# Attention gather-sum phase rewritten as an unrolled pipeline of four-step groups, with rows split into float32r high and low halves for the segment-sum matmuls

A Trainium2 kernel in raw Bass, reviewed for correctness before it was run.

## The reference

~~~python
import numpy as np
import jax
import jax.numpy as jnp
def _softmax(x, axis=-1):
    return jax.nn.softmax(x, axis=axis)
def _gelu(x):
    return jax.nn.gelu(x, approximate=True)
def _silu(x):
    return jax.nn.silu(x)
def _sigmoid(x):
    return jax.nn.sigmoid(x)
def _layernorm(x, axis=-1, eps=1e-05):
    m = jnp.mean(x, axis=axis, keepdims=True)
    v = jnp.var(x, axis=axis, keepdims=True)
    return (x - m) / jnp.sqrt(v + eps)
def _scatter_add(tgt, idx, src, axis=0):
    return tgt.at[idx].add(src)
def _segment_sum(src, seg, n):
    return jax.ops.segment_sum(src, seg, n)
kernel_name = 'mk_gnn_resnorm_d4_gnn_r8_c5eed4'
def setup_inputs(seed: int=0):
    np.random.seed(seed)
    _w = jnp.asarray
    def _rec_inputs():
        import jax
        import jax.numpy as jnp
        _gk = jax.random.key(seed)
        x = -8.776e-05 + 1 * jax.random.normal(jax.random.fold_in(_gk, 1), (6250, 256), jnp.float32)
        src = jax.random.randint(jax.random.fold_in(_gk, 2), (100000,), 0, 6250, jnp.int32)
        dst = jax.random.randint(jax.random.fold_in(_gk, 3), (100000,), 0, 6250, jnp.int32)
        _o = jnp.argsort(dst, stable=True)
        src = src[_o]
        dst = dst[_o]
        edge_attr_3 = -1.09012e-05 + 0.99985 * jax.random.normal(jax.random.fold_in(_gk, 12), (100000, 3), jnp.float32)
        edge_type_16 = jax.random.randint(jax.random.fold_in(_gk, 14), (100000,), 0, 16, jnp.int32)
        edge_type_20 = jax.random.randint(jax.random.fold_in(_gk, 15), (100000,), 0, 20, jnp.int32)
        edge_type_32 = jax.random.randint(jax.random.fold_in(_gk, 16), (100000,), 0, 32, jnp.int32)
        edge_weight1 = jax.random.uniform(jax.random.fold_in(_gk, 17), (100000, 1), jnp.float32, 0.0, 0.999998)
        return (x, src, dst, edge_attr_3, edge_type_16, edge_type_20, edge_type_32, edge_weight1)
    x, src, dst, edge_attr_3, edge_type_16, edge_type_20, edge_type_32, edge_weight1 = _rec_inputs()
    def _L0_gnn_setup():
        import jax, jax.numpy as jnp
        import numpy as np
        N_NODES = 2500
        N_EDGES = 40000
        IN_DIM = 256
        OUT_DIM = 256
        NUM_RELS = 32
        NUM_BASES = 8
        key = jax.random.key(seed)
        k1, k2, k3, k4, k5, k6, k7 = jax.random.split(key, 7)
        h = jax.random.normal(k1, (N_NODES, IN_DIM), dtype=jnp.float32)
        src = jax.random.randint(k2, (N_EDGES,), 0, N_NODES, dtype=jnp.int32)
        dst = jax.random.randint(k3, (N_EDGES,), 0, N_NODES, dtype=jnp.int32)
        rel_type = jax.random.randint(k4, (N_EDGES,), 0, NUM_RELS, dtype=jnp.int32)
        norm = jax.random.uniform(k5, (N_EDGES, 1), dtype=jnp.float32)
        scale_w = np.sqrt(2.0) * np.sqrt(6.0 / (IN_DIM + OUT_DIM))
        bases = jax.random.uniform(k6, (NUM_BASES, IN_DIM, OUT_DIM), dtype=jnp.float32, minval=-scale_w, maxval=scale_w)
        scale_c = np.sqrt(2.0) * np.sqrt(6.0 / (NUM_RELS + NUM_BASES))
        w_comp = jax.random.uniform(k7, (NUM_RELS, NUM_BASES), dtype=jnp.float32, minval=-scale_c, maxval=scale_c)
        return {'h': h, 'src': src, 'dst': dst, 'rel_type': rel_type, 'norm': norm, 'bases': bases, 'w_comp': w_comp}
    _L0_gnn_all = _L0_gnn_setup()
    _L0_gnn_in = {k: v for k, v in _L0_gnn_all.items() if k in ('bases', 'w_comp')}
    del _L0_gnn_all
    def _L1_gnn_setup():
        import jax, jax.numpy as jnp
        import numpy as np
        N_NODES = 6250
        N_EDGES = 100000
        NUM_RELS = 16
        FEAT = 256
        OUT = 256
        key = jax.random.key(seed)
        ks = jax.random.split(key, 7)
        h = jax.random.normal(ks[0], (N_NODES, FEAT), dtype=jnp.float32)
        norm = jax.random.uniform(ks[1], (N_EDGES, 1), dtype=jnp.float32)
        weight = jax.random.normal(ks[2], (NUM_RELS, FEAT, OUT), dtype=jnp.float32) * 0.05
        gate_weight = jax.random.normal(ks[3], (NUM_RELS, FEAT, 1), dtype=jnp.float32) * 0.05
        src = jax.random.randint(ks[4], (N_EDGES,), 0, N_NODES)
        dst = jax.random.randint(ks[5], (N_EDGES,), 0, N_NODES)
        rel_type = jax.random.randint(ks[6], (N_EDGES,), 0, NUM_RELS)
        return {'h': h, 'norm': norm, 'weight': weight, 'gate_weight': gate_weight, 'src': src, 'dst': dst, 'rel_type': rel_type}
    _L1_gnn_all = _L1_gnn_setup()
    _L1_gnn_in = {k: v for k, v in _L1_gnn_all.items() if k in ('weight', 'gate_weight')}
    del _L1_gnn_all
    def _L2_gnn_setup():
        import jax, jax.numpy as jnp
        import numpy as np
        N = 6250
        E = 50000
        IN = 256
        H = 8
        D = 32
        EF = 3
        key = jax.random.key(seed)
        ks = jax.random.split(key, 8)
        x = jax.random.normal(ks[0], (N, IN), dtype=jnp.float32)
        edge_index = jax.random.randint(ks[1], (2, E), 0, N, dtype=jnp.int64)
        edge_attr = jax.random.normal(ks[2], (E, EF), dtype=jnp.float32)
        W = jax.random.normal(ks[3], (H * D, IN), dtype=jnp.float32) * np.float32(np.sqrt(2.0 / (IN + H * D)))
        a_src = jax.random.normal(ks[4], (H, D), dtype=jnp.float32) * np.float32(np.sqrt(2.0 / (H + D)))
        a_dst = jax.random.normal(ks[5], (H, D), dtype=jnp.float32) * np.float32(np.sqrt(2.0 / (H + D)))
        edge_W = jax.random.normal(ks[6], (H * D, EF), dtype=jnp.float32) * np.float32(np.sqrt(2.0 / (EF + H * D)))
        edge_b = jnp.zeros((H * D,), dtype=jnp.float32)
        bias = jnp.zeros((H * D,), dtype=jnp.float32)
        return {'x': x, 'W': W, 'a_src': a_src, 'a_dst': a_dst, 'edge_W': edge_W, 'edge_b': edge_b, 'bias': bias, 'edge_attr': edge_attr, 'edge_index': edge_index}
    _L2_gnn_all = _L2_gnn_setup()
    _L2_gnn_in = {k: v for k, v in _L2_gnn_all.items() if k in ('W', 'a_src', 'a_dst', 'edge_W', 'edge_b', 'bias')}
    del _L2_gnn_all
    def _L3_gnn_setup():
        import jax, jax.numpy as jnp
        import numpy as np
        N_NODES = 1250
        N_EDGES = 40000
        NUM_RELS = 20
        IN_FEAT = 256
        OUT_FEAT = 256
        key = jax.random.key(seed)
        k1, k2, k3, k4, k5, k6 = jax.random.split(key, 6)
        h = jax.random.normal(k1, (N_NODES, IN_FEAT), dtype=jnp.float32)
        gain = float(np.sqrt(2.0))
        limit = gain * float(np.sqrt(6.0 / (IN_FEAT + OUT_FEAT)))
        weight = jax.random.uniform(k2, (NUM_RELS, IN_FEAT, OUT_FEAT), dtype=jnp.float32, minval=-limit, maxval=limit)
        norm = jax.random.uniform(k3, (N_EDGES, 1), dtype=jnp.float32)
        edge_src = jax.random.randint(k4, (N_EDGES,), 0, N_NODES, dtype=jnp.int32)
        edge_dst = jax.random.randint(k5, (N_EDGES,), 0, N_NODES, dtype=jnp.int32)
        rel_type = jax.random.randint(k6, (N_EDGES,), 0, NUM_RELS, dtype=jnp.int32)
        return {'h': h, 'weight': weight, 'norm': norm, 'edge_src': edge_src, 'edge_dst': edge_dst, 'rel_type': rel_type}
    _L3_gnn_all = _L3_gnn_setup()
    _L3_gnn_in = {k: v for k, v in _L3_gnn_all.items() if k in ('weight',)}
    del _L3_gnn_all
    return {'x': x, 'src': src, 'dst': dst, 'edge_attr_3': edge_attr_3, 'edge_type_16': edge_type_16, 'edge_type_20': edge_type_20, 'edge_type_32': edge_type_32, 'edge_weight1': edge_weight1, 'L0_gnn_bases': _L0_gnn_in['bases'], 'L0_gnn_w_comp': _L0_gnn_in['w_comp'], 'L1_gnn_weight': _L1_gnn_in['weight'], 'L1_gnn_gate_weight': _L1_gnn_in['gate_weight'], 'L2_gnn_W': _L2_gnn_in['W'], 'L2_gnn_a_src': _L2_gnn_in['a_src'], 'L2_gnn_a_dst': _L2_gnn_in['a_dst'], 'L2_gnn_edge_W': _L2_gnn_in['edge_W'], 'L2_gnn_edge_b': _L2_gnn_in['edge_b'], 'L2_gnn_bias': _L2_gnn_in['bias'], 'L3_gnn_weight': _L3_gnn_in['weight']}
def reference(x, src, dst, edge_attr_3, edge_type_16, edge_type_20, edge_type_32, edge_weight1, L0_gnn_bases, L0_gnn_w_comp, L1_gnn_weight, L1_gnn_gate_weight, L2_gnn_W, L2_gnn_a_src, L2_gnn_a_dst, L2_gnn_edge_W, L2_gnn_edge_b, L2_gnn_bias, L3_gnn_weight):
    import jax
    import jax.numpy as jnp
    def _L0_gnn_ref(h, src, dst, rel_type, norm, bases, w_comp):
        import jax, jax.numpy as jnp
        import numpy as np
        N_NODES = 2500
        N_EDGES = 40000
        IN_DIM = 256
        OUT_DIM = 256
        NUM_RELS = 32
        NUM_BASES = 8
        weight = jnp.einsum('rb,bio->rio', w_comp, bases)
        xw = jnp.einsum('ni,rio->nro', h, weight)
        msg = xw[src, rel_type] * norm
        out = jax.ops.segment_sum(msg, dst, num_segments=h.shape[0])
        return jax.nn.relu(out)
    def _L1_gnn_ref(h, norm, weight, gate_weight, src, dst, rel_type):
        import jax, jax.numpy as jnp
        import numpy as np
        N_NODES = 6250
        N_EDGES = 100000
        NUM_RELS = 16
        FEAT = 256
        OUT = 256
        n_nodes = h.shape[0]
        all_msg = jnp.einsum('nf,rfo->rno', h, weight)
        msg = all_msg[rel_type, src] * norm
        all_gate = jnp.einsum('nf,rf->rn', h, gate_weight[..., 0])
        gate = jax.nn.sigmoid(all_gate[rel_type, src])[:, None]
        msg = msg * gate
        agg = jax.ops.segment_sum(msg, dst, num_segments=n_nodes)
        return jax.nn.relu(agg)
    def _L2_gnn_ref(x, W, a_src, a_dst, edge_W, edge_b, bias, edge_attr, edge_index):
        import jax, jax.numpy as jnp
        import numpy as np
        N = 6250
        E = 50000
        IN = 256
        H = 8
        D = 32
        EF = 3
        n = x.shape[0]
        h = (x @ W.T).reshape(n, H, D)
        src, dst = (edge_index[0], edge_index[1])
        h_src = h[src]
        h_dst = h[dst]
        alpha = jnp.einsum('ehd,hd->eh', h_src, a_src) + jnp.einsum('ehd,hd->eh', h_dst, a_dst)
        enc = jax.nn.relu(edge_attr @ edge_W.T + edge_b).reshape(-1, H, D)
        alpha = alpha + jnp.sum(enc * h_dst, axis=-1)
        alpha = jnp.where(alpha >= 0, alpha, 0.2 * alpha)
        amax = jax.ops.segment_max(alpha, dst, num_segments=n)
        ex = jnp.exp(alpha - amax[dst])
        denom = jax.ops.segment_sum(ex, dst, num_segments=n)
        attn = ex / jnp.maximum(denom[dst], 1e-10)
        out = jax.ops.segment_sum(h_src * attn[..., None], dst, num_segments=n)
        return out.reshape(n, H * D) + bias
    def _L3_gnn_ref(h, weight, norm, edge_src, edge_dst, rel_type):
        import jax, jax.numpy as jnp
        import numpy as np
        N_NODES = 1250
        N_EDGES = 40000
        NUM_RELS = 20
        IN_FEAT = 256
        OUT_FEAT = 256
        h_all = jnp.einsum('ni,rio->nro', h, weight)
        msg = h_all[edge_src, rel_type] * norm
        agg = jax.ops.segment_sum(msg, edge_dst, num_segments=h.shape[0])
        return jax.nn.relu(agg)
    edge_index = jnp.stack([src, dst])
    x = _layernorm(x + _L0_gnn_ref(x, src, dst, edge_type_32, edge_weight1, L0_gnn_bases, L0_gnn_w_comp), axis=-1)
    x = _layernorm(x + _L1_gnn_ref(x, edge_weight1, L1_gnn_weight, L1_gnn_gate_weight, src, dst, edge_type_16), axis=-1)
    x = _layernorm(x + _L2_gnn_ref(x, L2_gnn_W, L2_gnn_a_src, L2_gnn_a_dst, L2_gnn_edge_W, L2_gnn_edge_b, L2_gnn_bias, edge_attr_3, edge_index), axis=-1)
    x = _layernorm(x + _L3_gnn_ref(x, L3_gnn_weight, edge_weight1, src, dst, edge_type_20), axis=-1)
    return x
_drawn_inputs = setup_inputs
def setup_inputs(seed=0):
    import zlib
    import numpy as np
    out = dict(_drawn_inputs(seed))
    spreads = {'L2_gnn_edge_b': (0.0, 0.1), 'L2_gnn_bias': (0.0, 0.1)}
    factors = {}
    for name, (base, spread) in spreads.items():
        noise = np.random.default_rng([zlib.crc32(name.encode()), seed]).standard_normal(out[name].shape)
        drawn = base * np.exp(spread * noise) if base else spread * noise
        out[name] = jnp.asarray(drawn.astype(out[name].dtype))
    for name, factor in factors.items():
        out[name] = (out[name] * factor).astype(out[name].dtype)
    return out
~~~

## The kernel before

This version passed the check below.

Parts that the change does not touch are left out, as marked.

~~~python
from contextlib import ExitStack
import concourse.bass as bass
from concourse import mybir
F32 = mybir.dt.float32
F32R = mybir.dt.float32r
I32 = mybir.dt.int32
U8 = mybir.dt.uint8
BF16 = mybir.dt.bfloat16
ALU = mybir.AluOpType
ACT = mybir.ActivationFunctionType
AX = mybir.AxisListType
P = 128
D = 256
HEADS, HD = 8, 32
HROW = HEADS * (HD + 1)
GROW = HEADS + D
W2C = D + 2 * HEADS
BASES = 8
R0, R1, R3 = 32, 16, 20
BIG = 1.0e30
EPS = 1e-5
G = 8
U = 2 * G
RH = 4
RU = RH * G
FIELDS = 9
DST, SRC, T32, T16, T20, NORM, ATTR = range(7)
def build(nc, x, edges, dst_last, bases, w_compT, w1, gate1T, w2, w2T, a_src, a_dst, edge_wT,
          edge_b, bias2, w3, ident_one, out, stop=None):
    N = out.shape[0]
    NWIN = x.shape[0] // P
    NW1 = -(-N // P)
    TILES = edges.shape[0]
    STEPS = TILES + NW1 - 1
    KP = -(-STEPS // RU) * RU
    KC = -(-KP // P)
    ITERS = KP // U
    RITERS = KP // RU
    QS = P // HEADS
    QM = KP // QS
    NSC = KP * HEADS
    BLK = 4
    assert NWIN % 2 == 0 and KP + G <= KC * P and KP % QS == 0 and QM % BLK == 0 and KP < 256 * 4
    table = nc.dram_tensor("table", (NWIN * P, R0 * D), F32).ap()
    w0_dram = nc.dram_tensor("w0_dram", (R0, D, D), F32).ap()
    attr_dram = nc.dram_tensor("attr_dram", (KC * P, 9, P), BF16).ap()
    place_dram = nc.dram_tensor("place_dram", (KP // G + 1, G * P), BF16).ap()
    rows_dram = nc.dram_tensor("rows_dram", (KP // G, P, G * GROW), F32).ap()
    gat_table = nc.dram_tensor("gat_table", (NWIN * P, GROW), F32).ap()
    with ExitStack() as ctx:
        def sb(name, shape, dt=F32):
            return ctx.enter_context(nc.sbuf_tensor(name, shape, dt))
        def sb_both(name, shape):
            with nc.sbuf_tensor(name, shape, F32) as plain:
                pass
            return plain, sb(name + "_r", shape, F32R)
        def sem(name):
            return ctx.enter_context(nc.semaphore(name))
        X = sb("X", [P, NWIN, D])
        A = sb("A", [P, 2 * NSC + 16])
# ... lines 61 to 79 left out
        S = sb("S", [P, G, HEADS])
# ... lines 81 to 83 left out
        ps = ctx.enter_context(nc.psum_tensor("ps", [P, 8, 512], F32))
        acc = A[:, 0:NWIN * GROW].rearrange("p (w c) -> p w c", c=GROW)
        UNIT = 3 * 512
        WHALF = 12 * 2 * D
# ... lines 88 to 95 left out
        place = work[:, 1024:2048].bitcast(BF16).rearrange("p (h c) -> p h c", h=2)
        def w_rel(rels, low):
            return W_r[:, low * WHALF:low * WHALF + 2 * rels * D].rearrange("p (c n) -> p c n", c=2)
        alpha = A[:, 0:NSC].rearrange("p (k h) -> p k h", h=HEADS)
        hbuf = W[:, 0:NWIN * HROW].rearrange("p (w c) -> p w c", c=HROW)
        w2ext = work[:, 1024:1024 + 2 * W2C].rearrange("p (c o) -> p c o", c=2)
        gate_w = work[:, 1536:1536 + 2 * R1].rearrange("p (c r) -> p c r", c=2)
        gat_stage = A[:, 0:2 * W2C].rearrange("p (u c) -> p u c", u=2)
        w2nat = onehot[:, 0:4, :].rearrange("p (c a) b -> p c (a b)", c=2)
        gat_rows = gat_table.rearrange("(w p) c -> w p c", p=P)
        def row_halves(more):
            m = more.rearrange("p (s c) -> p s c", c=GROW)
            return [ring[:, 0:G, :], ring[:, G:U, :], m[:, 0:G, :], m[:, G:U, :]]
        score_rows = row_halves(A[:, 2 * NSC - U * GROW:2 * NSC])
        sum_rows = row_halves(W[:, 0:U * GROW])
        walk_ring = W[:, 0:RU * D].rearrange("p (s c) -> p s c", c=D)
        assert NSC + 1280 + 4 * HROW <= 2 * NSC - U * GROW and U * GROW <= NSC
        alphaT = W[:, 0:NSC]
        keyT = W[:, NSC:2 * NSC]
        maxT = W[:, NSC:2 * NSC]
        penalty = A[:, 0:NSC + 1]
        prefix = A[:, NSC + 8:2 * NSC + 8]
        ex = W[:, NSC:2 * NSC].rearrange("p (k h) -> p k h", h=HEADS)
        span = KC * P
        dl_i = A[0:NW1, 0:TILES].bitcast(I32)
        dl_f = A[0:NW1, 800:800 + TILES]
        k_i = A[0:NW1, 1600:1600 + span].bitcast(I32)
# ... lines 123 to 141 left out
        IB = D // 4
        HB = IB // 2
# ... lines 144 to 205 left out
        walk0 = Walk("s0", 0, R0, 0, p0[0].table)
        walk1 = Walk("s1", RITERS, R1, 1, p1[0].table)
        walk3 = Walk("s3", 3 * RITERS, R3, 2, p3[0].table)
        gw = Walk("sg", 2 * RITERS, 1, 0, None)
        g_copied, g_turned, g_xt, g_out, g_row, g_hbuf = (sem("g_" + n) for n in (
            "copied", "turned", "xt", "out", "row", "hbuf"))
        g_stored = [sem(f"g_stored{u}") for u in range(2)]
        (a_targets, a_ones, a_encps, a_relu, a_hd, a_prod, a_red, a_alpha) = (
            sem("a_" + n) for n in ("targets", "ones", "encps", "relu", "hd", "prod", "red", "alpha"))
        a_attr = [sem(f"a_attr{h}") for h in range(2)]
        a_spill = [sem(f"a_spill{h}") for h in range(RH)]
        m_copied, m_turned, m_evac, m_exp, m_back, m_out, m_cols, m_row = (sem("m_" + n) for n in (
            "copied", "turned", "evac", "exp", "back", "out", "cols", "row"))
        b_row = [sem(f"b_row{h}") for h in range(RH)]
        b_exp, b_mult, b_onehot, b_done, b_added = (sem("b_" + n) for n in (
            "exp", "mult", "onehot", "done", "added"))
        def relational(ps_list, walk_):
            return [(part, p) for p in ps_list for part in ("split", "pass")] + [("walk", walk_)]
        PHASES = ([("setup", None), ("weights", p0[0])] + relational(p0, walk0) + [("norm", 0)] + relational(p1, walk1) +
                  [("norm", 1), ("heads", None), ("gat_rows", None), ("scores", None), ("softmax", None),
                   ("gather_sum", None), ("norm", 2)] + relational(p3, walk3) + [("norm", 3)])
        if stop is not None:
            PHASES = PHASES[:stop]
        def run(eng, parts):
            for n, (name, what) in enumerate(PHASES):
                if name in parts:
                    parts[name](what)
                eng.drain().then_inc(bar, 1)
# ... lines 234 to 236 left out
        def _(sp):
# ... lines 238 to 241 left out
            def setup(_):
# ... lines 243 to 246 left out
                for half in range(2):
# ... lines 248 to 253 left out
                    for n in range(4):
                        sp.wait_ge(u_wevac, 16 * half + 4 * n + 4)
                        for i4 in range(4):
                            i0 = i4 * IB + half * HB + n * 8
# ... lines 258 to 317 left out
            def store_gat_rows(_):
                with sp.Fori(0, NWIN // 2) as i:
                    for u in range(2):
                        sp.wait_ge(g_row, i * 2 + (u + 3))
                        sp.dma_start(gat_rows[bass.ds(i * 2 + u, 1)].squeeze(0), gat_stage[:, u, 0:GROW]).then_inc(g_stored[u], 16)
                for u in range(2):
                    sp.wait_ge(g_stored[u], 16 * (NWIN // 2) + 16)
            def spill(_):
                sp.wait_ge(a_ones, 1)
                def attributes(i, h):
                    for j in range(3):
                        sp.dma_start(attrT[32 * j:32 * j + 9, h % 2, :].rearrange("c (k e) -> c k e", e=P),
                                     attr_dram[bass.ds(i * RU + h * G, G)].rearrange("k c e -> c k e")).then_inc(a_attr[h % 2], 16)
                    sp.dma_start(place[:, h % 2, :], place_dram[bass.ds(i * RH + h, 1)].squeeze(0).partition_broadcast(P)).then_inc(a_attr[h % 2], 16)
                attributes(0, 0)
                with sp.Fori(0, RITERS) as i:
                    for h in range(RH):
                        sp.wait_ge(a_hd, i * (2 * G) + ((h + 1) * G // 2 + G // 2))
                        attributes(i, h + 1)
                        for j in range(G):
                            sp.wait_ge(got[h * G + j], gw.arrived(i))
                        sp.dma_start(rows_dram[bass.ds(i * RH + h, 1)].squeeze(0).rearrange("p (s c) -> p s c", c=GROW),
                                     score_rows[h]).then_inc(a_spill[h], 16)
                for h in range(RH):
                    sp.wait_ge(a_spill[h], 16 * RITERS + 16)
            def load_bias(_):
                load(ring[:, 0, 0:D], bias2.partition_broadcast(P))
                sp.wait_ge(loaded, seen[0])
                sp.sem_inc(z_done, 1)
            def reload(_):
                with sp.Fori(0, RITERS) as i:
                    for h in range(RH):
                        sp.wait_ge(b_done, i * RU + (h * G + G))
                        sp.dma_start(sum_rows[h], rows_dram[bass.ds(i * RH + h, 1)].squeeze(0).rearrange("p (s c) -> p s c", c=GROW)
                                     ).then_inc(b_row[h], 16)
            run(sp, {"setup": setup, "weights": weights, "pass": store_table, "norm": norm_loads,
                     "gat_rows": store_gat_rows, "scores": spill, "softmax": load_bias, "gather_sum": reload})
            full = N // P
            sp.dma_start(out[0:full * P, :].rearrange("(w p) c -> p w c", p=P), X[:, 0:full, :]).then_inc(stored, 16)
            sp.dma_start(out[full * P:N, :], X[0:N - full * P, full, :]).then_inc(stored, 16)
            sp.wait_ge(stored, 32)
        @block.gpsimd
        def _(pool):
            def setup(_):
                pool.iota(w128_i, [[0, 1]], base=0, channel_multiplier=P).then_inc(u_iota, 1)
                pool.iota(k_i, [[1, span]], base=0, channel_multiplier=0).then_inc(u_iota, 1)
                pool.iota(step_i, [[P, KC]], base=0, channel_multiplier=1).then_inc(u_iota, 1)
                pool.iota(iota[:, :], [[1, P]], base=0, channel_multiplier=0,
                          allow_small_or_imprecise_dtypes=True).then_inc(u_iota, 1)
                pool.iota(col[:, 7:8], [[0, 1]], base=0, channel_multiplier=1,
                          allow_small_or_imprecise_dtypes=True).then_inc(u_iota, 1)
                pool.memset(ident[:, :], 0.0).then_inc(u_ident, 1)
                pool.wait_ge(u_ident, 1)
                pool.affine_select(out=ident[:, :], in_=ident[:, :], compare_op=ALU.not_equal, fill=1.0,
                                   base=0, pattern=[[-1, P]], channel_multiplier=1).then_inc(u_ident, 1)
                pool.wait_ge(u_tile, 1)
                for c in range(KC):
                    pool.indirect_dma_start(out=rec[:, c, :, :].rearrange("p f e -> p (f e)").bitcast(I32), out_offset=None,
                                            in_=edges.rearrange("t f e -> t (f e)"),
                                            in_offset=bass.IndirectOffsetOnAxis(ap=tile_i[:, c:c + 1], axis=0)).then_inc(u_rec, 16)
                pool.wait_ge(u_rec, 16 * KC)
            def gather(src, places, wk, spilled=None):
                halves = len(places)
                with pool.Fori(0, KP // (halves * G)) as i:
                    for h, place_ in enumerate(places):
                        pool.wait_ge(wk.ix_ready, i * halves + (h + 1))
                        if spilled is not None:
                            pool.wait_ge(spilled[h], i * 16 + 16)
                        pool.sem_inc(claimed, 1)
                        for j in range(G):
                            pool.indirect_dma_start(out=place_[:, j, :], out_offset=None, in_=src,
                                                    in_offset=bass.IndirectOffsetOnAxis(ap=ix[:, h, j:j + 1], axis=0)
                                                    ).then_inc(got[h * G + j], 16)
            def walk(wk):
                src = wk.table.rearrange("(a o) -> a o", o=D)
                pool.wait_ge(wk.ix_ready, 1)
                for s in range(KP):
                    if s >= RU:
                        pool.wait_ge(wk.step_done, s - RU + 1)
                    pool.indirect_dma_start(out=walk_ring[:, s % RU, :], out_offset=None, in_=src,
                                            in_offset=bass.IndirectOffsetOnAxis(ap=idx[:, s:s + 1], axis=0)).then_inc(got[s % RU], 16)
            def scores(_):
                gather(gat_table, score_rows, gw, a_spill)
            def weigh(_):
                with pool.Fori(0, RITERS) as i:
                    for h, half in enumerate(sum_rows):
                        rows = half[:, :, HEADS:GROW].rearrange("p k (h d) -> p k h d", d=HD)
                        pool.wait_ge(b_exp, i * RH + (h + 1))
                        pool.tensor_tensor(rows, rows, half[:, :, 0:HEADS].unsqueeze(3).to_broadcast([P, G, HEADS, HD]),
                                           ALU.mult).then_inc(b_mult, 1)
            def add_bias(_):
                pool.wait_ge(z_done, 1)
                pool.tensor_tensor(X[:, :, :], X[:, :, :], ring[:, 0:1, 0:D].to_broadcast([P, NWIN, D]), ALU.add).then_inc(z_biased, 1)
            run(pool, {"setup": setup, "walk": walk, "scores": scores, "softmax": add_bias, "gather_sum": weigh})
        @block.vector
        def _(dve):
            done = [0]
            def ch(ins):
                ins.then_inc(dve_done, 1)
                done[0] += 1
                dve.wait_ge(dve_done, done[0])
            def setup(_):
                ch(dve.memset(wsel, 0.0))
# ... lines 421 to 457 left out
                for c in range(KC):
                    dve.tensor_scalar(rows32[:, c], recf[:, c, DST, :], tile_f[:, c:c + 1], -1.0, ALU.subtract, ALU.max).then_inc(u_rows, 1)
                dve.wait_ge(u_rows, KC)
                ch(dve.tensor_scalar(rows16, rows32, float(P), None, ALU.min))
# ... lines 462 to 466 left out
            def split(ps_):
                for b in range(ps_.banks):
                    bank = slice(b * 512, (b + 1) * 512)
                    low = w_rel(ps_.rels, 1)[:, :, bank]
                    dve.wait_ge(q_w_high, b + (1 + ps_.before["w_high"]))
                    dve.tensor_tensor(low, ps_.raw[:, :, bank], w_rel(ps_.rels, 0)[:, :, bank].bitcast(F32), ALU.subtract).then_inc(q_w_low, 1)
            def copies(ps_):
                def to_place(window, u):
                    if ps_.norms is not None:
                        normalise(window, xs[:, u, :], q_copied)
                        normalise(window)
                    else:
                        dve.tensor_copy(xs[:, u, :], X[:, bass.ds(window, 1), :].squeeze(1)).then_inc(q_copied, 1)
                def body(i, more):
                    for u in range(2):
                        turned = ps[:, 6 + u, 0:D].rearrange("p (c n) -> p c n", c=2)
                        dve.wait_ge(q_turned, i * 2 + (u + 1 + ps_.before["turned"]))
                        dve.tensor_copy(xt_high[:, u, :, :], turned).then_inc(q_xt_high, 1)
                        if more:
                            to_place(i * 2 + (u + 2), u)
                        dve.wait_ge(q_xt_high, i * 2 + (u + 1 + ps_.before["xt_high"]))
                        dve.tensor_tensor(xt_low[:, u, :, :], turned, xt_high[:, u, :, :].bitcast(F32), ALU.subtract).then_inc(q_xt_ready, 1)
                for u in range(2):
                    to_place(u, u)
                with dve.Fori(0, NWIN // 2 - 1) as i:
                    body(i, True)
                body(NWIN // 2 - 1, False)
            def window_registers(i, h):
                _, regs = nc.values_load_multi_w_load_instructions(
                    win[0:1, bass.ds(i * U + h * G, G)], engines=[dve.engine], min_val=0, max_val=NWIN - 1,
                    skip_runtime_bounds_check_because="a step's window counts windows that have begun, at most all of them")
                return regs
            def steps(width, weighed, onehot_ready, step_done, added, granted):
                def build(s, j):
                    dve.tensor_scalar(onehot[:, j, :], iota[:, :], dloc[:, s], norm[:, s] if weighed else None, ALU.is_equal,
                                      ALU.mult if weighed else ALU.bypass).then_inc(onehot_ready, 1)
                for j in range(G):
                    build(slice(j, j + 1), j)
                with dve.Fori(0, ITERS) as i:
                    for h in range(2):
                        regs = window_registers(i, h)
                        for j in range(G):
                            dve.wait_ge(step_done, i * U + (h * G + j + 1 + granted))
                            build(bass.ds(i * U + (h * G + j + G), 1), j)
                            dve.wait_ge(added, i * U + (h * G + j + G))
                            a = acc[:, bass.ds(regs[j], 1), 0:width].squeeze(1)
                            dve.tensor_tensor(a, a, ps[:, j, 0:width], ALU.add).then_inc(added, 1)
                dve.wait_ge(added, KP + G)
                dve.wait_ge(onehot_ready, KP + G)
            def walk(wk):
                ch(dve.scalar_tensor_tensor(idx[:, 0:KP], srcf[:, :], float(wk.rels), types[:, wk.tcol, :], ALU.mult, ALU.add))
                dve.sem_inc(wk.ix_ready, 1)
                ch(dve.memset(A[:, 0:NWIN * GROW], 0.0))
                for j in range(G):
                    dve.tensor_scalar(onehot[:, j, :], iota[:, :], dloc[:, j:j + 1], norm[:, j:j + 1], ALU.is_equal,
                                      ALU.mult).then_inc(wk.onehot_ready, 1)
                for s in range(KP):
                    if s % 16 == 0:
                        _, regs = nc.values_load_multi_w_load_instructions(
                            win[0:1, s:s + 16], engines=[dve.engine], min_val=0, max_val=NWIN - 1,
                            skip_runtime_bounds_check_because="a step's window counts windows that have begun, at most all of them")
                    dve.wait_ge(wk.step_done, s + 1)
                    if s + G < KP:
                        b = slice(s + G, s + G + 1)
                        dve.tensor_scalar(onehot[:, s % G, :], iota[:, :], dloc[:, b], norm[:, b], ALU.is_equal,
                                          ALU.mult).then_inc(wk.onehot_ready, 1)
                    if s:
                        dve.wait_ge(wk.added, s)
                    a = acc[:, bass.ds(regs[s % 16], 1), 0:D].squeeze(1)
                    dve.tensor_tensor(a, a, ps[:, s % G, 0:D], ALU.add).then_inc(wk.added, 1)
                dve.wait_ge(wk.added, KP)
            def normalise(window, to=None, done_=ln_normed):
                row = X[:, bass.ds(window, 1), :].squeeze(1)
                dve.tensor_scalar(row if to is None else to, row, stat[:, 0, bass.ds(window, 1)],
                                  stat[:, 2, bass.ds(window, 1)], ALU.subtract, ALU.mult).then_inc(done_, 1)
            def residual_norm(layer):
                mean, var, rstd = stat[:, 0, :], stat[:, 1, :], stat[:, 2, :]
# ... lines 544 to 556 left out
                with dve.Fori(0, NWIN // 2) as i:
                    for u in range(2):
                        dve.bn_stats(row_stats[:, bass.ds(i * 2 + u, 1), :].squeeze(1),
                                     X[:, bass.ds(i * 2 + u, 1), :].squeeze(1)).then_inc(ln_stats, 1)
                dve.wait_ge(ln_stats, NWIN * (layer + 1))
                mean_e, dev_e, mean_o, dev_o = (row_stats[:, :, n] for n in (1, 2, 4, 5))
# ... lines 563 to 590 left out
            def gat_rows_(_):
                dve.sem_inc(g_hbuf, 2)
                with dve.Fori(0, NWIN // 2) as i:
                    for u in range(2):
                        dve.tensor_copy(xs[:, u, :], X[:, bass.ds(i * 2 + u, 1), :].squeeze(1)).then_inc(g_copied, 1)
                    for u in range(2):
                        dve.wait_ge(g_turned, i * 2 + (u + 1))
                        dve.tensor_copy(xt[:, u, :, :], ps[:, 6 + u, 0:D].rearrange("p (c n) -> p c n", c=2)).then_inc(g_xt, 1)
                    for u in range(2):
                        dve.wait_ge(g_row, i * 2 + (u + 3))
                        row = hbuf[:, bass.ds(i * 2 + u, 1), :].squeeze(1).rearrange("p (h d) -> p h d", d=HD + 1)
                        dve.tensor_copy(row[:, :, 0:HD], gat_stage[:, u, HEADS:HEADS + D].rearrange("p (h d) -> p h d", d=HD))
                        dve.tensor_copy(row[:, :, HD:HD + 1], gat_stage[:, u, HEADS + D:W2C].unsqueeze(2)).then_inc(g_hbuf, 1)
            def scores(_):
                ch(dve.tensor_copy(idx[:, 0:KP], srcf[:, :]))
# ... lines 606 to 615 left out
                def target_matrices(i, h):
                    dve.wait_ge(a_attr[h % 2], i * (64 * RH // 2) + (h // 2 * 64 + 64))
                    dve.tensor_scalar(targets[h % 2], place[:, h % 2, :], col[:, 7:8], None, ALU.is_equal).then_inc(a_targets, 1)
                target_matrices(0, 0)
                with dve.Fori(0, RITERS) as i:
                    for h in range(RH):
                        def reduce_pair(n, q):
                            dve.wait_ge(a_prod, n + 3)
                            if q == 0:
                                dve.wait_ge(a_alpha, i * RH + (h + 1))
                            dve.tensor_reduce(S[:, 2 * q:2 * q + 2, :], prod[:, q % 2].rearrange("p e (h d) -> p e h d", d=HD + 1),
                                              AX.X, ALU.add).then_inc(a_red, 1)
                        for q in range(4):
                            n = i * (2 * G) + (h * 4 + q)
# ... lines 630 to 632 left out
                            dve.tensor_tensor(prod[:, q % 2], enc[:, q % 2], ps[:, 4 + 2 * (q % 2):6 + 2 * (q % 2), 0:HROW],
                                              ALU.mult).then_inc(a_prod, 1)
                            if q == 1:
                                target_matrices(i, h + 1)
# ... lines 637 to 642 left out
                        dve.tensor_tensor(alpha[:, bass.ds(i * RU + h * G, G), :], S[:, :, :],
                                          score_rows[h][:, :, 0:HEADS], ALU.add).then_inc(a_alpha, 1)
                        dve.wait_ge(a_alpha, i * RH + (h + 2))
                        dve.tensor_copy(ix[:, h, :], idx[:, bass.ds(i * RU + (h * G + RU), G)]).then_inc(gw.ix_ready, 1)
                dve.wait_ge(gw.ix_ready, RH * RITERS + RH)
            def softmax(_):
                ch(dve.scalar_tensor_tensor(A[:, 0:NSC], A[:, 0:NSC], 0.2, A[:, 0:NSC], ALU.mult, ALU.max))
# ... lines 650 to 711 left out
                ch(dve.tensor_copy(col[:, 6:7], ps[:, 1, 0:1]))
                ch(dve.tensor_tensor_scan(maxT[:, ::-1], penalty[:, 1:NSC + 1][:, ::-1], prefix[:, ::-1], col[:, 6:7], ALU.add, ALU.max))
                ch(dve.tensor_tensor(alphaT, alphaT, maxT, ALU.subtract))
                dve.sem_inc(m_back, 1)
                dve.sem_inc(m_out, 1)
                exq = W[:, NSC:2 * NSC].rearrange("p (q m h) -> p q m h", q=QS, h=HEADS)
                with dve.Fori(0, QM // BLK) as i:
                    dve.wait_ge(m_back, i + 2)
                    for b in range(BLK):
                        ins = dve.tensor_copy(exq[:, :, bass.ds(i * BLK + b, 1), :].squeeze(2),
                                              ps[:, 2, b * P:(b + 1) * P].rearrange("p (q h) -> p q h", h=HEADS))
                    ins.then_inc(m_out, 1)
                ch(dve.memset(A[:, 0:NWIN * GROW], 0.0))
            def gather_sum(_):
                dve.sem_inc(b_added, G)
                steps(GROW, False, b_onehot, b_done, b_added, RU)
            run(dve, {"setup": setup, "split": split, "pass": copies, "walk": walk, "norm": residual_norm, "heads": heads,
                      "gat_rows": gat_rows_, "scores": scores, "softmax": softmax, "gather_sum": gather_sum})
        @block.scalar
        def _(act):
            def setup(_):
                for m in range(32):
                    n = m // 4
                    act.wait_ge(u_wps, m + 1)
                    if m % 4 == 0 and n >= 2:
                        act.wait_ge(u_wst[n % 2], 64 * (n // 2))
                    act.activation(wout[:, n % 2, (m % 4) * 512:(m % 4 + 1) * 512], ps[:, 6 + m % 2, :], ACT.Copy).then_inc(u_wevac, 1)
            def split(ps_):
                for b in range(ps_.banks):
                    bank = slice(b * 512, (b + 1) * 512)
                    act.activation(w_rel(ps_.rels, 0)[:, :, bank], ps_.raw[:, :, bank], ACT.Copy).then_inc(q_w_high, 1)
            def evacuate(ps_):
                act.sem_inc(q_bank_free, ps_.banks)
# ... lines 745 to 748 left out
                with act.Fori(0, NWIN // 2) as i:
                    for u in range(2):
                        if ps_.gated:
# ... lines 752 to 755 left out
                            else:
                                act.activation(gate[:, u, :], of_window, ACT.Copy).then_inc(q_gate_ready, 1)
                            act.wait_ge(q_gate_ready, i * 2 + (u + 3 + ps_.before["gate_ready"]))
                        for v in range(2):
# ... lines 760 to 773 left out
                        if ps_.makes_gates:
                            act.activation(of_window, gate[:, u, :], ACT.Copy).then_inc(q_gates_kept, 1)
            def std(layer):
                act.wait_ge(ln_var, layer + 1)
                act.activation(stat[:, 2, :], stat[:, 1, :], ACT.Sqrt).then_inc(ln_std, 1)
            def gat_rows_(_):
# ... lines 780 to 782 left out
                with act.Fori(0, NWIN // 2) as i:
                    for u in range(2):
                        act.wait_ge(g_out, i * 2 + (u + 1))
                        act.wait_ge(g_stored[u], i * 16 + 16)
                        act.wait_ge(g_hbuf, i * 2 + (u + 1))
                        act.activation(gat_stage[:, u, :], ps[:, u, 0:W2C], ACT.Copy).then_inc(g_row, 1)
            def scores(_):
                act.sem_inc(a_relu, 2)
# ... lines 791 to 796 left out
                        act.wait_ge(a_prod, n + 1)
                        act.activation(enc[:, e], ps[:, 2 * e:2 * e + 2, 0:HROW], ACT.Relu).then_inc(a_relu, 1)
            def softmax(_):
                act.sem_inc(m_evac, 2)
                with act.Fori(0, QM // BLK) as i:
                    act.wait_ge(m_turned, i + 2)
                    act.activation(W[:, bass.ds(i * 512, 512)], ps[:, 0, :], ACT.Copy).then_inc(m_evac, 1)
                    act.activation(W[:, bass.ds(i * 512 + NSC, 512)], ps[:, 1, :], ACT.Copy).then_inc(m_evac, 1)
                with act.Fori(0, QM // BLK) as i:
                    act.wait_ge(m_back, i + 1)
                    act.activation(work[:, 0:512], W[:, bass.ds(i * 512, 512)], ACT.Exp).then_inc(m_exp, 1)
            def exps(_):
                with act.Fori(0, RITERS) as i:
                    for h in range(RH):
                        act.wait_ge(b_row[h], i * 16 + 16)
                        act.activation(sum_rows[h][:, :, 0:HEADS], ex[:, bass.ds(i * RU + h * G, G), :], ACT.Copy).then_inc(b_exp, 1)
            run(act, {"setup": setup, "split": split, "pass": evacuate, "norm": std, "gat_rows": gat_rows_,
                      "scores": scores, "softmax": softmax, "gather_sum": exps})
        @block.tensor
        def _(pe):
            def setup(_):
                pe.wait_ge(u_below, 1)
                for c in range(2):
                    pe.matmul(ps[:, c, 0:span // 2], ones_rows, below[:, c * (span // 2):(c + 1) * (span // 2)], start=True, stop=True)
                for c in range(KC):
                    ins = pe.matmul(ps[:, 2, c:c + 1], below[:, c * P:(c + 1) * P], ones_col, start=True, stop=True)
                ins.then_inc(u_win, 1)
                pe.wait_ge(u_wrow, 64)
                for m in range(32):
                    if m % 16 == 0:
                        pe.wait_ge(u_half, 64 * (m // 16 + 1))
                    if m >= 2:
                        pe.wait_ge(u_wevac, m - 1)
                    pe.matmul(ps[:, 6 + m % 2, :], wsel, basesS[:, (m % 16) * 512:(m % 16 + 1) * 512], start=True, stop=True).then_inc(u_wps, 1)
                pe.wait_ge(u_recf, 1)
                pe.wait_ge(u_ident, 2)
                for f in range(6):
                    for c in range(KC):
                        m = f * KC + c
                        if m >= 3:
                            pe.wait_ge(u_evac, m - 2)
                        pe.transpose(ps[:, 3 + m % 3, 0:P], recf[:, c, f, :] if f < 5 else rec[:, c, NORM, :], ident[:, :]).then_inc(u_turned, 1)
            def turn(i, copied, turned_):
                for u in range(2):
# ... lines 841 to 874 left out
            def walk(wk):
                for s in range(KP):
                    pe.wait_ge(got[s % RU], wk.arrived(s // RU))
                    pe.wait_ge(wk.onehot_ready, s + 1)
                    if s >= G:
                        pe.wait_ge(wk.added, s - G + 1)
                    pe.matmul(ps[:, s % G, 0:D], onehot[:, s % G, :], walk_ring[:, s % RU, :], start=True, stop=True).then_inc(wk.step_done, 1)
            def heads(_):
                for c in range(2):
# ... lines 884 to 896 left out
            def scores(_):
                pe.sem_inc(a_hd, G)
                targets = [onehot, targets1[:, :].rearrange("p (k e) -> p k e", e=P)]
                with pe.Fori(0, RITERS) as i:
                    for h in range(RH):
                        _, regs = nc.values_load_multi_w_load_instructions(
                            win[0:1, bass.ds(i * RU + h * G, G)], engines=[pe.engine], min_val=0, max_val=NWIN - 1,
                            skip_runtime_bounds_check_because="a step's window counts windows that have begun, at most all of them")
                        pe.wait_ge(a_attr[h % 2], i * (64 * RH // 2) + (h // 2 * 64 + 64))
                        for q in range(4):
                            n, e = i * (2 * G) + (h * 4 + q), q % 2
# ... lines 908 to 912 left out
                            if q == 0:
                                pe.wait_ge(a_targets, i * RH + (h + 1))
                            pe.wait_ge(a_prod, n + 1)
                            for k in range(2):
# ... lines 917 to 920 left out
            def softmax(_):
# ... lines 922 to 929 left out
                for r in range(2):
                    pe.wait_ge(m_cols, 2 * r + 1)
                    for n in ((0, 1, 2, 3) if r == 0 else (3,)):
                        k = n if r == 0 else 0
                        ins = pe.transpose(ps[0:1, 0, k * P:(k + 1) * P], col[:, n:n + 1], ident[:, :])
                    ins.then_inc(m_row, 1)
                    pe.wait_ge(m_cols, 2 * r + 2)
                    for k, n in (((0, 4), (1, 5), (2, 7)) if r == 0 else ((0, 7),)):
                        ins = pe.transpose(ps[:, 1, k:k + 1], rowv(n, 1), one)
                    ins.then_inc(m_row, 1)
                with pe.Fori(0, QM // BLK) as i:
                    pe.wait_ge(m_exp, i + 1)
                    pe.wait_ge(m_out, i + 1)
                    for b in range(BLK):
                        ins = pe.transpose(ps[:, 2, b * P:(b + 1) * P], work[:, b * P:(b + 1) * P], ident[:, :])
                    ins.then_inc(m_back, 1)
            def gather_sum(_):
                pe.sem_inc(b_done, RU)
                with pe.Fori(0, RITERS) as i:
                    for h in range(RH):
                        pe.wait_ge(b_mult, i * RH + (h + 1))
                        for j in range(G):
                            s = i * RU + (h * G + j)
                            pe.wait_ge(b_onehot, s + 1)
                            pe.wait_ge(b_added, s + 1)
                            pe.matmul(ps[:, j, 0:GROW], onehot[:, j, :], sum_rows[h][:, j, :], start=True, stop=True).then_inc(b_done, 1)
            run(pe, {"setup": setup, "pass": products, "walk": walk, "heads": heads, "gat_rows": gat_rows_,
                     "scores": scores, "softmax": softmax, "gather_sum": gather_sum})
def kernel(**inputs):
    import numpy as np
    import concourse.bacc as bacc
    from concourse.bass_utils import run_bass_kernel_spmd
    v = {k: np.asarray(a) for k, a in inputs.items()}
    E, N = v["dst"].shape[0], v["x"].shape[0]
    tiles = -(-E // P)
    pad = tiles * P - E
    def edge_rows(a, fill=0):
        return np.pad(np.ascontiguousarray(a), (0, pad), constant_values=fill).view(np.int32).reshape(tiles, 1, P)
    attr = v["edge_attr_3"]
    edges = np.concatenate(
# ... lines 970 to 982 left out
    args = {k: nc.dram_tensor("in_" + k, a.shape, mybir.dt.from_np(a.dtype), kind="ExternalInput").ap() for k, a in arrays.items()}
    out = nc.dram_tensor("out_0", (N, D), F32, kind="ExternalOutput").ap()
# ... lines 985 to 988 left out
~~~

## The change

The attention layer's segment sum multiplied plain float32 rows by a float32 one-hot. The rewrite rounds each weighted row to a float32r high half, computes the remainder as a float32r low half, and accumulates both in PSUM against an exact 0/1 float32r mark matrix, so the matmuls use the faster format and keep nearly full precision. Rows arrive in groups of four through four slots of `ring`, and the halves rotate through three buffers in the dead part of `W`. SP, ACT, Pool, PE and DVE run as one unrolled pipeline shaped like the existing `walk`.

~~~diff
--- before.py
+++ after.py
@@ -106,9 +106,14 @@
         def row_halves(more):
             m = more.rearrange("p (s c) -> p s c", c=GROW)
             return [ring[:, 0:G, :], ring[:, G:U, :], m[:, 0:G, :], m[:, G:U, :]]
         score_rows = row_halves(A[:, 2 * NSC - U * GROW:2 * NSC])
-        sum_rows = row_halves(W[:, 0:U * GROW])
+        SG = 4
+        SGROUPS = KP // SG
+        sum_rows = [ring[:, g * SG:(g + 1) * SG, :] for g in range(4)]
+        sum_halves = [W_r[:, g * 2 * SG * GROW:(g + 1) * 2 * SG * GROW].rearrange("p (t s c) -> p t s c", t=2, c=GROW) for g in range(3)]
+        sum_marks = work_r[:, 0:G * P].rearrange("p (s e) -> p s e", e=P)
+        assert 3 * 2 * SG * GROW <= NSC
         walk_ring = W[:, 0:RU * D].rearrange("p (s c) -> p s c", c=D)
         assert NSC + 1280 + 4 * HROW <= 2 * NSC - U * GROW and U * GROW <= NSC
         alphaT = W[:, 0:NSC]
         keyT = W[:, NSC:2 * NSC]
@@ -215,11 +220,11 @@
         a_attr = [sem(f"a_attr{h}") for h in range(2)]
         a_spill = [sem(f"a_spill{h}") for h in range(RH)]
         m_copied, m_turned, m_evac, m_exp, m_back, m_out, m_cols, m_row = (sem("m_" + n) for n in (
             "copied", "turned", "evac", "exp", "back", "out", "cols", "row"))
-        b_row = [sem(f"b_row{h}") for h in range(RH)]
-        b_exp, b_mult, b_onehot, b_done, b_added = (sem("b_" + n) for n in (
-            "exp", "mult", "onehot", "done", "added"))
+        b_row = [sem(f"b_row{h}") for h in range(4)]
+        b_exp, b_mult, b_high, b_low, b_onehot, b_done, b_added = (sem("b_" + n) for n in (
+            "exp", "mult", "high", "low", "onehot", "done", "added"))
         def relational(ps_list, walk_):
             return [(part, p) for p in ps_list for part in ("split", "pass")] + [("walk", walk_)]
         PHASES = ([("setup", None), ("weights", p0[0])] + relational(p0, walk0) + [("norm", 0)] + relational(p1, walk1) +
                   [("norm", 1), ("heads", None), ("gat_rows", None), ("scores", None), ("softmax", None),
@@ -344,13 +349,13 @@
                 load(ring[:, 0, 0:D], bias2.partition_broadcast(P))
                 sp.wait_ge(loaded, seen[0])
                 sp.sem_inc(z_done, 1)
             def reload(_):
-                with sp.Fori(0, RITERS) as i:
-                    for h in range(RH):
-                        sp.wait_ge(b_done, i * RU + (h * G + G))
-                        sp.dma_start(sum_rows[h], rows_dram[bass.ds(i * RH + h, 1)].squeeze(0).rearrange("p (s c) -> p s c", c=GROW)
-                                     ).then_inc(b_row[h], 16)
+                for g in range(SGROUPS):
+                    if g >= 4:
+                        sp.wait_ge(b_low, g - 3)
+                    sp.dma_start(sum_rows[g % 4], rows_dram[g // 2].rearrange("p (s c) -> p s c", c=GROW)[:, (g % 2) * SG:(g % 2 + 1) * SG, :]
+                                 ).then_inc(b_row[g % 4], 16)
             run(sp, {"setup": setup, "weights": weights, "pass": store_table, "norm": norm_loads,
                      "gat_rows": store_gat_rows, "scores": spill, "softmax": load_bias, "gather_sum": reload})
             full = N // P
             sp.dma_start(out[0:full * P, :].rearrange("(w p) c -> p w c", p=P), X[:, 0:full, :]).then_inc(stored, 16)
@@ -398,14 +403,21 @@
                                             in_offset=bass.IndirectOffsetOnAxis(ap=idx[:, s:s + 1], axis=0)).then_inc(got[s % RU], 16)
             def scores(_):
                 gather(gat_table, score_rows, gw, a_spill)
             def weigh(_):
-                with pool.Fori(0, RITERS) as i:
-                    for h, half in enumerate(sum_rows):
-                        rows = half[:, :, HEADS:GROW].rearrange("p k (h d) -> p k h d", d=HD)
-                        pool.wait_ge(b_exp, i * RH + (h + 1))
-                        pool.tensor_tensor(rows, rows, half[:, :, 0:HEADS].unsqueeze(3).to_broadcast([P, G, HEADS, HD]),
-                                           ALU.mult).then_inc(b_mult, 1)
+                def product(g):
+                    group = sum_rows[g % 4]
+                    rows = group[:, :, HEADS:GROW].rearrange("p k (h d) -> p k h d", d=HD)
+                    pool.wait_ge(b_exp, g + 1)
+                    pool.tensor_tensor(rows, rows, group[:, :, 0:HEADS].unsqueeze(3).to_broadcast([P, SG, HEADS, HD]),
+                                       ALU.mult).then_inc(b_mult, 1)
+                product(0)
+                for g in range(SGROUPS):
+                    if g + 1 < SGROUPS:
+                        product(g + 1)
+                    pool.wait_ge(b_high, g + 1)
+                    pool.tensor_tensor(sum_halves[g % 3][:, 1], sum_rows[g % 4], sum_halves[g % 3][:, 0].bitcast(F32),
+                                       ALU.subtract).then_inc(b_low, 1)
             def add_bias(_):
                 pool.wait_ge(z_done, 1)
                 pool.tensor_tensor(X[:, :, :], X[:, :, :], ring[:, 0:1, 0:D].to_broadcast([P, NWIN, D]), ALU.add).then_inc(z_biased, 1)
             run(pool, {"setup": setup, "walk": walk, "scores": scores, "softmax": add_bias, "gather_sum": weigh})
@@ -490,30 +502,8 @@
                     to_place(u, u)
                 with dve.Fori(0, NWIN // 2 - 1) as i:
                     body(i, True)
                 body(NWIN // 2 - 1, False)
-            def window_registers(i, h):
-                _, regs = nc.values_load_multi_w_load_instructions(
-                    win[0:1, bass.ds(i * U + h * G, G)], engines=[dve.engine], min_val=0, max_val=NWIN - 1,
-                    skip_runtime_bounds_check_because="a step's window counts windows that have begun, at most all of them")
-                return regs
-            def steps(width, weighed, onehot_ready, step_done, added, granted):
-                def build(s, j):
-                    dve.tensor_scalar(onehot[:, j, :], iota[:, :], dloc[:, s], norm[:, s] if weighed else None, ALU.is_equal,
-                                      ALU.mult if weighed else ALU.bypass).then_inc(onehot_ready, 1)
-                for j in range(G):
-                    build(slice(j, j + 1), j)
-                with dve.Fori(0, ITERS) as i:
-                    for h in range(2):
-                        regs = window_registers(i, h)
-                        for j in range(G):
-                            dve.wait_ge(step_done, i * U + (h * G + j + 1 + granted))
-                            build(bass.ds(i * U + (h * G + j + G), 1), j)
-                            dve.wait_ge(added, i * U + (h * G + j + G))
-                            a = acc[:, bass.ds(regs[j], 1), 0:width].squeeze(1)
-                            dve.tensor_tensor(a, a, ps[:, j, 0:width], ALU.add).then_inc(added, 1)
-                dve.wait_ge(added, KP + G)
-                dve.wait_ge(onehot_ready, KP + G)
             def walk(wk):
                 ch(dve.scalar_tensor_tensor(idx[:, 0:KP], srcf[:, :], float(wk.rels), types[:, wk.tcol, :], ALU.mult, ALU.add))
                 dve.sem_inc(wk.ix_ready, 1)
                 ch(dve.memset(A[:, 0:NWIN * GROW], 0.0))
@@ -722,10 +712,25 @@
                                               ps[:, 2, b * P:(b + 1) * P].rearrange("p (q h) -> p q h", h=HEADS))
                     ins.then_inc(m_out, 1)
                 ch(dve.memset(A[:, 0:NWIN * GROW], 0.0))
             def gather_sum(_):
-                dve.sem_inc(b_added, G)
-                steps(GROW, False, b_onehot, b_done, b_added, RU)
+                def mark(k):
+                    return dve.tensor_scalar(sum_marks[:, k % G, :], iota[:, :], dloc[:, k:k + 1], None, ALU.is_equal).then_inc(b_onehot, 1)
+                for k in range(G):
+                    mark(k)
+                for s in range(KP):
+                    if s % 16 == 0:
+                        _, regs = nc.values_load_multi_w_load_instructions(
+                            win[0:1, s:s + 16], engines=[dve.engine], min_val=0, max_val=NWIN - 1,
+                            skip_runtime_bounds_check_because="a step's window counts windows that have begun, at most all of them")
+                    dve.wait_ge(b_done, s + 1)
+                    if s + G < KP:
+                        mark(s + G)
+                    if s:
+                        dve.wait_ge(b_added, s)
+                    a = acc[:, bass.ds(regs[s % 16], 1), :].squeeze(1)
+                    dve.tensor_tensor(a, a, ps[:, s % G, 0:GROW], ALU.add).then_inc(b_added, 1)
+                dve.wait_ge(b_added, KP)
             run(dve, {"setup": setup, "split": split, "pass": copies, "walk": walk, "norm": residual_norm, "heads": heads,
                       "gat_rows": gat_rows_, "scores": scores, "softmax": softmax, "gather_sum": gather_sum})
         @block.scalar
         def _(act):
@@ -805,12 +810,20 @@
                 with act.Fori(0, QM // BLK) as i:
                     act.wait_ge(m_back, i + 1)
                     act.activation(work[:, 0:512], W[:, bass.ds(i * 512, 512)], ACT.Exp).then_inc(m_exp, 1)
             def exps(_):
-                with act.Fori(0, RITERS) as i:
-                    for h in range(RH):
-                        act.wait_ge(b_row[h], i * 16 + 16)
-                        act.activation(sum_rows[h][:, :, 0:HEADS], ex[:, bass.ds(i * RU + h * G, G), :], ACT.Copy).then_inc(b_exp, 1)
+                def exp_columns(g):
+                    act.wait_ge(b_row[g % 4], 16 * (g // 4) + 16)
+                    act.activation(sum_rows[g % 4][:, :, 0:HEADS], ex[:, g * SG:(g + 1) * SG, :], ACT.Copy).then_inc(b_exp, 1)
+                exp_columns(0)
+                exp_columns(1)
+                for g in range(SGROUPS):
+                    if g >= 3:
+                        act.wait_ge(b_done, (g - 2) * SG)
+                    act.wait_ge(b_mult, g + 1)
+                    act.activation(sum_halves[g % 3][:, 0], sum_rows[g % 4], ACT.Copy).then_inc(b_high, 1)
+                    if g + 2 < SGROUPS:
+                        exp_columns(g + 2)
             run(act, {"setup": setup, "split": split, "pass": evacuate, "norm": std, "gat_rows": gat_rows_,
                       "scores": scores, "softmax": softmax, "gather_sum": exps})
         @block.tensor
         def _(pe):
@@ -943,17 +956,16 @@
                     for b in range(BLK):
                         ins = pe.transpose(ps[:, 2, b * P:(b + 1) * P], work[:, b * P:(b + 1) * P], ident[:, :])
                     ins.then_inc(m_back, 1)
             def gather_sum(_):
-                pe.sem_inc(b_done, RU)
-                with pe.Fori(0, RITERS) as i:
-                    for h in range(RH):
-                        pe.wait_ge(b_mult, i * RH + (h + 1))
-                        for j in range(G):
-                            s = i * RU + (h * G + j)
-                            pe.wait_ge(b_onehot, s + 1)
-                            pe.wait_ge(b_added, s + 1)
-                            pe.matmul(ps[:, j, 0:GROW], onehot[:, j, :], sum_rows[h][:, j, :], start=True, stop=True).then_inc(b_done, 1)
+                for s in range(KP):
+                    high, low = (sum_halves[s // SG % 3][:, t, s % SG, :] for t in range(2))
+                    pe.wait_ge(b_onehot, s + 1)
+                    pe.wait_ge(b_low, s // SG + 1)
+                    if s >= G:
+                        pe.wait_ge(b_added, s - G + 1)
+                    pe.matmul(ps[:, s % G, 0:GROW], sum_marks[:, s % G, :], high, start=True, stop=False)
+                    pe.matmul(ps[:, s % G, 0:GROW], sum_marks[:, s % G, :], low, start=False, stop=True).then_inc(b_done, 1)
             run(pe, {"setup": setup, "pass": products, "walk": walk, "heads": heads, "gat_rows": gat_rows_,
                      "scores": scores, "softmax": softmax, "gather_sum": gather_sum})
 def kernel(**inputs):
     import numpy as np
~~~

## The check

The check is the build for the chip, then a run in the instruction-level simulator with its race detector on. The run must end, and the outputs must be finite and agree with the reference within bounds. The ways it can end:

A. it passes
B. a data race: two accesses to the same memory (SBUF, PSUM or DRAM) that nothing orders, a PSUM bank conflict among them
C. a semaphore race: a wait that different increments can meet, or an increment or clear that is not ordered with a wait and can change what the wait sees
D. deadlock or hang: instructions wait on each other for ever, whether the build finds the cycle, the simulator stops, or the run times out
E. NaN or inf turns up in an output or on the way
F. wrong values: finite, but they differ from the reference by more than the check allows
G. a read of memory that was never written or still holds another tile's data, or an access out of bounds
H. the build refuses the kernel: no space, an operand or instruction that the hardware rules do not allow, or a check of the builder such as low-precision accumulation
I. the chip stops the program with an error

## The review, before the run

Sizes: TILES = 782, NW1 = 49, STEPS = 830, so KP = 832, NSC = 6656 and SGROUPS = 208. NWIN is taken as 50.

**Space.** `sum_halves` ends at 3·2·4·264 = 6336, below `ex`, which starts at 6656 in `W`. `alphaT`, which it overlays, is last read by the Exp loop of the softmax phase. `sum_marks` takes 1024 columns of `work`, whose softmax use is also over. `ring` last held the bias, read by `add_bias`. Each phase ends in `eng.drain().then_inc(bar, 1)`.

**Row slots (`sum_rows[g % 4]`).**
- SP reloads group g after `sp.wait_ge(b_low, g - 3)`, so low(g-4) is complete. Pool had waited `b_high` before that, so ACT's read is finished too.
- Each `b_row` semaphore has one DMA in flight. ACT waits for 16·(g//4)+16, exactly that slot's load.
- ACT writes the eight exp columns, and Pool multiplies after `b_exp >= g + 1`. ACT copies after `b_mult >= g + 1`, and Pool subtracts after `b_high >= g + 1`.
- Pool therefore reads its own product only after a semaphore chain through ACT. This matters because the GPSIMD Engine Reference of the Trainium skill says consecutive Pool instructions are not a barrier.

**Half buffers (`sum_halves[g % 3]`).** For g >= 3 ACT waits `b_done >= (g - 2) * SG`, which means every step of group g-3 is done. Pool's write of half 1 inherits that through `b_high`. PE waits `b_low >= s // SG + 1`, which covers both halves. High(g+3) cannot overwrite what low(g) still reads, because PE's completion of group g already depended on low(g).

**Marks and banks.** Eight marks are built first. `mark(s + G)` reuses a slot after `b_done >= s + 1`. PE reuses bank s % 8 after `b_added >= s - 7`, so step s-8 has been read. DVE reads a bank only after the second matmul's increment, and no other engine touches PSUM here. The read-modify-write of `acc` is serialised by `dve.wait_ge(b_added, s)`. This is the discipline of `walk`, which passed.

**Counts.** The old initial credits (`sem_inc(b_done, RU)` and `sem_inc(b_added, G)`) are gone, and every new wait counts from zero. The phase appears once. `b_done`, `b_added` and `b_onehot` end at 832; `b_high` and `b_low` end at 208.

**Deadlock.** ACT runs e0 e1 h0 e2 h1 e3 h2 e4 h3, where e is the exp copy and h the high copy. Pool runs p0 p1 l0 p2 l1 p3 l2, where p is the product and l the low subtract. Product p(g+1) needs e(g+1), which ACT issues before h(g). The load for e(g+2) needs l(g-2), which precedes p(g) in Pool. High h(g) needs the matmuls of group g-3, which need l(g-3). Every edge points backwards, so there is no cycle.

**Indices.** `rows_dram[g // 2]` with steps `(g % 2) * SG` onward matches the spill order i·RH+h, eight steps a block. `ex[:, g * SG:(g + 1) * SG, :]` names the same steps. The window registers repeat `walk`'s sixteen-step loads.

**Accumulation and numerics.** The first matmul has `start=True` and the second `start=False`, on the same bank and columns. By the PSUM page of the Trainium skill, the second then adds onto bits the first just set. Marks are exactly 0 or 1. The low half restores what the high rounding dropped, so only its own rounding remains. Every byte read is written first.

**Least trust.** Pool writes a float32r output in `pool.tensor_tensor(sum_halves[g % 3][:, 1], ...)`. In the code shown, only ACT and DVE wrote that type before. It is an ordinary output conversion with float32 inputs, and no rule shown forbids it. `work_r` is declared in omitted lines, but `xt_high[...].bitcast(F32)` shows float32r views of this kind in use. The removed `steps` and `window_registers` have no other visible caller.

A 86%, B 3%, C 1%, D 2%, E 1%, F 2%, G 1%, H 4%, I 0%.

Forecast: A

## The result

The version passed the check. It also gave the right result on a Trainium2 chip.

## Which parts matter

Each of these was run through the same check:

- the change without its part at lines 348 to 407 (from `with sp.Fori(0, RITERS) as i:`) of the kernel before: was refused by the build ("AssertionError: in_.size() = 270336, out.size() = 135168 in_.shape = (128, 8, 264), out.shape = (128, 4, 264) /   line 241, in build: @block.sync /   line 358, in _: run(sp, {"setup": setup, "weights": weights, "pass": store_table, "norm": norm_loads,")
- the change without its part at lines 494 to 515 (from `def window_registers(i, h):`) of the kernel before: passed the check
- the change without its part at lines 809 to 955 (from `with act.Fori(0, RITERS) as i:`) of the kernel before: was refused by the build ("AssertionError: activation free size mismatch: AP[0] has 32 elements per partition, AP[1] has 64 elements per partition /   line 735, in build: @block.scalar /   line 818, in _: run(act, {"setup": setup, "split": split, "pass": evacuate, "norm": std, "gat_rows": gat_rows_,")

## Why

The new gather-sum phase holds because each reused buffer has one wait that counts its previous reader. The counts come out with KP = 832 steps in SGROUPS = 208 groups of four.

**Row slots in `ring`.** SP refills slot g % 4 only after `sp.wait_ge(b_low, g - 3)`. `b_low` reaches g - 3 when the subtract of group g - 4, the slot's last user, completes. That subtract came after `pool.wait_ge(b_high, g + 1)` for its own group, so ACT's read of the slot is over too. A wait one lower would let the load overwrite rows that the subtract still reads (not run).

**Half buffers.** Group g reuses what group g - 3 held. The last step of group g - 3 is (g - 2)·4 - 1, so `act.wait_ge(b_done, (g - 2) * SG)` is exactly enough. Pool's half inherits the order through `b_high`. With (g - 3) in that line, ACT could overwrite rows that PE still reads (not run).

**Banks and marks.** PE writes bank s % 8 after `pe.wait_ge(b_added, s - G + 1)`, so DVE has read step s - 8. DVE waits `b_done` at s + 1 before it reads the bank and before `mark(s + G)` replaces the mark just used. Only the second matmul increments `b_done`, so DVE cannot read a sum with its low half missing. `dve.wait_ge(b_added, s)` puts each add into `acc` after the one before.

**Credits.** The old code began with `pe.sem_inc(b_done, RU)` and `dve.sem_inc(b_added, G)`. Both are gone, and the new waits count from zero. Had the first stayed, DVE would have passed its `b_done` waits up to 32 steps early (not run).

**No deadlock.** ACT issues `exp_columns(g + 2)` after the high copy of group g. The load for group g + 2 needs the subtract of group g - 2, which stands earlier in Pool's code. Had ACT stood at the exp copy of group g + 4 before the high copy of group g, the cycle would close. ACT would wait on SP's load, SP on Pool's subtract of group g, and Pool on that later high copy (not run).

**Numbers.** Marks come from `ALU.is_equal` without the norm factor, so they are 0 or 1. High plus low restores the row up to the rounding of the low half, and `start=True` then `start=False` adds the two on one bank. `acc` is zeroed at the end of the softmax phase by `ch(dve.memset(A[:, 0:NWIN * GROW], 0.0))`.

**Space.** The halves end at column 6336 of `W`, and `ex` begins at NSC = 6656.

**The partial runs.** Keeping the old reload and weigh was refused with `in_.shape = (128, 8, 264), out.shape = (128, 4, 264)`: eight-step loads do not fit four-step slots. Keeping the old ACT and PE code was refused with 32 elements against 64, which is 4·8 against 8·8. The full version passed without `window_registers` and `steps`, and keeping them passed too, so the new code does not call them. The two refusals show that SP's loads and ACT's copies must use the group size of the slots. That Pool and PE must follow is read from the code, and DVE's loop goes step by step.

They do not test the waits, because both refusals came at build. Nor do they show whether the low half is needed to meet the bounds. The ordering account rests on the code and on the full version passing with the race detector on.

## On a chip

The simulator pass alone leaves open whether float32r rounding by ACT and Pool, and the chip's own timing, give the same sums. The run on a Trainium2 chip gave the right result, so that is answered for that run; nothing shown covers other timings or other inputs.

## The review in hindsight

The forecast was right. What decided it was counting each reuse against the completion of the previous user, above all `b_low` at g - 3 for the slots and `b_done` at (g - 2)·4 for the halves, and then ordering the ACT and Pool sequences to show that every dependence points backwards. The remark that `steps` and `window_registers` have no other caller is borne out by the full version, which was built and passed without them.

One argument was overstated. The review says the chain through ACT "matters because" consecutive Pool instructions are not a barrier. The hazard on that page concerns partitions written by a different core. Here the product and the subtract work on the same partitions, core for core, so that hazard does not arise. The chain is needed anyway for ACT's high copy, so the conclusion stands.

The place it trusted least, Pool's float32r output, was accepted by the build and gave right values.

## What to carry to other kernels

When a pipeline changes its group size, change loader, producers and consumers together and compare the element counts: both partial runs that mixed four-step and eight-step parts were refused at build. For each rotating buffer, write down every instruction that last reads it and check that the reuse wait covers the completion of each, directly or through a chain of waits. If initial credits are removed, recount every wait on that semaphore from the value it then starts with, which is zero here.
